# Recurrence chain: the high fp16 halves and the state decay moved from the Vector engine to the Scalar engine, with scratch buffers merged

A Trainium2 kernel in raw Bass, reviewed for correctness before it was run.

## The reference

~~~python
import numpy as np
import jax
import jax.numpy as jnp
def _softmax(x, axis=-1):
    return jax.nn.softmax(x, axis=axis)
def _gelu(x):
    return jax.nn.gelu(x, approximate=True)
def _silu(x):
    return jax.nn.silu(x)
def _sigmoid(x):
    return jax.nn.sigmoid(x)
def _layernorm(x, axis=-1, eps=1e-05):
    m = jnp.mean(x, axis=axis, keepdims=True)
    v = jnp.var(x, axis=axis, keepdims=True)
    return (x - m) / jnp.sqrt(v + eps)
def _scatter_add(tgt, idx, src, axis=0):
    return tgt.at[idx].add(src)
def _segment_sum(src, seg, n):
    return jax.ops.segment_sum(src, seg, n)
kernel_name = 'mk_seq_postln_d1_jaxref_r4_ac0502'
def setup_inputs(seed: int=0):
    np.random.seed(seed)
    _w = jnp.asarray
    def _L0_attn_setup():
        import jax, jax.numpy as jnp
        import numpy as np
        B, L, D, H = (4, 1024, 256, 16)
        LN_EPS = 1e-05
        def _gated_delta_rule(q, k, v, lam, beta, d):
            def step(S, inp):
                k_t, v_t, q_t = inp
                S = lam * S
                u = beta * (v_t - jnp.einsum('kv,k->v', S, k_t))
                S = S + k_t[:, None] * u[None, :]
                o = jnp.einsum('kv,k->v', S, q_t)
                return (S, o)
            def scan_one(k_h, v_h, q_h):
                S0 = jnp.zeros((d, d), dtype=q.dtype)
                _, o = jax.lax.scan(step, S0, (k_h, v_h, q_h))
                return o
            return jax.vmap(scan_one)(k, v, q)
        key = jax.random.key(seed)
        k0, k1 = jax.random.split(key, 2)
        x = jax.random.normal(k0, (B, L, D), dtype=jnp.float32)
        W = jax.random.normal(k1, (D, D), dtype=jnp.float32) / jnp.sqrt(D).astype(jnp.float32)
        ln_gamma = jnp.ones((D,), dtype=jnp.float32)
        ln_beta = jnp.zeros((D,), dtype=jnp.float32)
        eta = jnp.asarray(0.01, dtype=jnp.float32)
        lam_logit = jnp.asarray(np.log(0.99) - np.log(0.01), dtype=jnp.float32)
        return {'x': x, 'W': W, 'ln_gamma': ln_gamma, 'ln_beta': ln_beta, 'eta': eta, 'lam_logit': lam_logit}
    _L0_attn_in = _L0_attn_setup()
    def _L0_ffn_setup():
        import jax, jax.numpy as jnp
        import numpy as np
        DIM = 256
        HIDDEN = 768
        SCALE = 1.0 / 127.0
        def _dequant(w_int, dtype):
            return w_int.astype(dtype) * jnp.asarray(SCALE, dtype)
        key = jax.random.key(seed)
        k_x, k_g, k_u, k_d = jax.random.split(key, 4)
        x = jax.random.normal(k_x, (4, 512, DIM), dtype=jnp.float32)
        w_gate = jax.random.randint(k_g, (HIDDEN, DIM), -127, 128, dtype=jnp.int32)
        w_up = jax.random.randint(k_u, (HIDDEN, DIM), -127, 128, dtype=jnp.int32)
        w_down = jax.random.randint(k_d, (DIM, HIDDEN), -127, 128, dtype=jnp.int32)
        return {'x': x, 'w_gate': w_gate, 'w_up': w_up, 'w_down': w_down}
    _L0_ffn_in = _L0_ffn_setup()
    _d = {'L0_attn_x': _L0_attn_in['x'], 'L0_attn_W': _L0_attn_in['W'], 'L0_attn_ln_gamma': _L0_attn_in['ln_gamma'], 'L0_attn_ln_beta': _L0_attn_in['ln_beta'], 'L0_attn_eta': _L0_attn_in['eta'], 'L0_attn_lam_logit': _L0_attn_in['lam_logit'], 'L0_ffn_w_gate': _L0_ffn_in['w_gate'], 'L0_ffn_w_up': _L0_ffn_in['w_up'], 'L0_ffn_w_down': _L0_ffn_in['w_down']}
    _x0 = _d['L0_attn_x']
    _d['L0_attn_x'] = jax.random.normal(jax.random.fold_in(jax.random.key(seed), 1), (8, 2048, 256), dtype=_x0.dtype)
    del _x0
    return _d
def reference(L0_attn_x, L0_attn_W, L0_attn_ln_gamma, L0_attn_ln_beta, L0_attn_eta, L0_attn_lam_logit, L0_ffn_w_gate, L0_ffn_w_up, L0_ffn_w_down):
    def _L0_attn_ref(x, W, ln_gamma, ln_beta, eta, lam_logit):
        import jax, jax.numpy as jnp
        import numpy as np
        B, L, D, H = (4, 1024, 256, 16)
        LN_EPS = 1e-05
        def _gated_delta_rule(q, k, v, lam, beta, d):
            def step(S, inp):
                k_t, v_t, q_t = inp
                S = lam * S
                u = beta * (v_t - jnp.einsum('kv,k->v', S, k_t))
                S = S + k_t[:, None] * u[None, :]
                o = jnp.einsum('kv,k->v', S, q_t)
                return (S, o)
            def scan_one(k_h, v_h, q_h):
                S0 = jnp.zeros((d, d), dtype=q.dtype)
                _, o = jax.lax.scan(step, S0, (k_h, v_h, q_h))
                return o
            return jax.vmap(scan_one)(k, v, q)
        Bx, Lx, Dx = x.shape
        d = Dx // H
        lam = jax.nn.sigmoid(lam_logit)
        beta = eta * (1.0 - lam) / d
        x_act = jnp.tanh(x)
        static_out = jnp.einsum('bld,ed->ble', x_act, W)
        def to_heads(t):
            return t.reshape(Bx, Lx, H, d).transpose(0, 2, 1, 3).reshape(Bx * H, Lx, d)
        q = to_heads(x_act)
        k = q
        v = to_heads(static_out)
        o = _gated_delta_rule(q, k, v, lam, beta, d)
        o_dyn = o.reshape(Bx, H, Lx, d).transpose(0, 2, 1, 3).reshape(Bx, Lx, Dx)
        y = static_out + o_dyn
        mu = jnp.mean(y, axis=-1, keepdims=True)
        var = jnp.mean(jnp.square(y - mu), axis=-1, keepdims=True)
        return (y - mu) * jax.lax.rsqrt(var + LN_EPS) * ln_gamma + ln_beta
    def _L0_ffn_ref(x, w_gate, w_up, w_down):
        import jax, jax.numpy as jnp
        import numpy as np
        DIM = 256
        HIDDEN = 768
        SCALE = 1.0 / 127.0
        def _dequant(w_int, dtype):
            return w_int.astype(dtype) * jnp.asarray(SCALE, dtype)
        wg = _dequant(w_gate, x.dtype)
        wu = _dequant(w_up, x.dtype)
        wd = _dequant(w_down, x.dtype)
        gate = jnp.einsum('bsd,hd->bsh', x, wg)
        up = jnp.einsum('bsd,hd->bsh', x, wu)
        h = jax.nn.silu(gate) * up
        return jnp.einsum('bsh,dh->bsd', h, wd)
    x = L0_attn_x
    x = _layernorm(x + _L0_attn_ref(x, L0_attn_W, L0_attn_ln_gamma, L0_attn_ln_beta, L0_attn_eta, L0_attn_lam_logit), axis=-1)
    x = _layernorm(x + _L0_ffn_ref(x, L0_ffn_w_gate, L0_ffn_w_up, L0_ffn_w_down), axis=-1)
    return x
_drawn_inputs = setup_inputs
def setup_inputs(seed=0):
    import zlib
    import numpy as np
    out = dict(_drawn_inputs(seed))
    spreads = {'L0_attn_ln_gamma': (1.0, 0.2), 'L0_attn_ln_beta': (0.0, 0.1)}
    factors = {}
    for name, (base, spread) in spreads.items():
        noise = np.random.default_rng([zlib.crc32(name.encode()), seed]).standard_normal(out[name].shape)
        drawn = base * np.exp(spread * noise) if base else spread * noise
        out[name] = jnp.asarray(drawn.astype(out[name].dtype))
    for name, factor in factors.items():
        out[name] = (out[name] * factor).astype(out[name].dtype)
    return out
~~~

## The kernel before

This version passed the check below.

Parts that the change does not touch are left out, as marked.

~~~python
from contextlib import ExitStack
import concourse.bass as bass
from concourse import mybir
F32 = mybir.dt.float32
F16 = mybir.dt.float16
I32 = mybir.dt.int32
ALU = mybir.AluOpType
ACT = mybir.ActivationFunctionType
AX = mybir.AxisListType
P = 128
B, L, D = 8, 2048, 256
H, DH = 16, 16
C = P // B
NW = 4
T = NW * C
NS = L // T
TOK = NW * P
HID = 768
NHT = HID // P
LN_EPS = 1e-5
W_SCALE = 1.0 / 127.0
XS = 2048.0
WS = 1024.0
KS = 4096.0
TS = 256.0
RS = 64.0
SS = 1024.0
HS = 0.25
def build(nc, x, W, ln_gamma, ln_beta, eta, lam_logit, w_gate, w_up, w_down, out):
    ctx = ExitStack()
    with ctx:
        def sb(name, shape, dt=F32):
            return ctx.enter_context(nc.sbuf_tensor(name, shape, dt))
        def sem(name):
            return ctx.enter_context(nc.semaphore(name))
        ident = sb("ident", [P, P])
        ident16 = sb("ident16", [P, P], F16)
        w_t = sb("w_t", [P, 2, 2, D], F16)
        wg_t = sb("wg_t", [P, 2, HID], F16)
        wu_t = sb("wu_t", [P, 2, HID], F16)
        wd_t = sb("wd_t", [P, NHT, D], F16)
        gamma = sb("gamma", [P, D])
        lnb = sb("lnb", [P, D])
        sc = sb("sc", [P, 8])
        ETA, LOGIT, OML, LAM, BETA, NBETA, BETAS, BETAR = range(8)
        powers = sb("powers", [P, C + 1])
        rpowers = sb("rpowers", [P, C])
        step_of = sb("step_of", [P, C])
        ctmp = sb("ctmp", [P, 2, C])
        dcol = sb("dcol", [P, 1])
        kcol = sb("kcol", [P, 1])
        nmask = sb("nmask", [P, C, C])
        mhalf = sb("mhalf", [P, NW])
        minus = sb("minus", [P, NW])
        eps = sb("eps", [P, NW])
        epsq = sb("epsq", [P, NW])
        carrier = sb("carrier", [P, 1])
        xa = sb("xa", [P, NW, D])
        k16 = sb("k16", [P, 2, H, DH, 2, 2], F16)
        nb = sb("nb", [P, 2, NW, H])
        xt = sb("xt", [P, 2, 2, B, C, NW], F16)
        E = [sb(f"e{p}", [P, 2, H, B, C, NW], F16) for p in range(2)]
        gs = sb("gs", [P, H, C, NW])
        gh = sb("gh", [P, C, C, NW])
        xb = gh[:, :, :, :].rearrange("p i j n -> p (i j n)").bitcast(F16)\
            .rearrange("p (z h i n) -> p z h i n", z=2, h=H, i=C)
        tt = sb("tt", [P, C, C, NW])
        tmp = gs[:, 0:C - 1, :, :]
        t16 = gs[:, :, :, :].rearrange("p h j n -> p (h j n)").bitcast(F16)\
            .rearrange("p (z j i n) -> p z j i n", z=2, j=C, i=C)
        tb = sb("tb", [P, 2, H, B, C, NW], F16)
        kb = [sb(f"kb{g}", [P, H, B, DH, 2, 2], F16) for g in range(2)]
        v = sb("v", [P, 2, NW, D])
        S = sb("S", [P, D])
        S16 = sb("S16", [P, 2, D], F16)
        R = sb("R", [P, D])
        R16 = sb("R16", [P, 2, D], F16)
        U16 = sb("U16", [P, 2, 2, D], F16)
        bu = sb("bu", [P, D])
        xr = sb("xr", [P, NW, D])
        st1 = sb("st1", [P, NW, 6])
        mv1 = sb("mv1", [P, NW, 2])
        rs1 = sb("rs1", [P, NW])
        nm1 = sb("nm1", [P, NW])
        st2 = sb("st2", [P, NW, 6])
        mv2 = sb("mv2", [P, NW, 2])
        rs2 = sb("rs2", [P, NW])
        nm2 = sb("nm2", [P, NW])
        st3 = sb("st3", [P, NW, 6])
        mv3 = sb("mv3", [P, NW, 2])
        rs3 = sb("rs3", [P, NW])
        nm3 = sb("nm3", [P, NW])
        x1hi = sb("x1hi", [P, 2, TOK], F16)
        x1lo = sb("x1lo", [P, 2, TOK], F16)
        gate = sb("gate", [P, 2, TOK])
        res = gate[:, :, :].rearrange("p k (n d) -> p (k n) d", d=D)
        hhi = sb("hhi", [P, NHT, TOK], F16)
        hlo = sb("hlo", [P, NHT, TOK], F16)
        sq = hhi[:, 0:4, :].rearrange("p t m -> p (t m)").bitcast(F32)\
            .rearrange("p (n d) -> p n d", n=NW)
        pc = ctx.enter_context(nc.psum_tensor("pc", [P, 512], F32))
        pc2 = pc[:, :].rearrange("p (z d) -> p z d", z=2)
        pf = [ctx.enter_context(nc.psum_tensor(f"pf{i}", [P, 512], F32)) for i in range(2)]
        pg = [ctx.enter_context(nc.psum_tensor(f"pg{i}", [P, 512], F32)) for i in range(2)]
        pu = [ctx.enter_context(nc.psum_tensor(f"pu{i}", [P, 512], F32)) for i in range(2)]
        pd = ctx.enter_context(nc.psum_tensor("pd", [P, 512], F32))
        scr_x = nc.dram_tensor("scr_x", [2, P, 2, B, T], F16).ap()
        scr_g = nc.dram_tensor("scr_g", [B, C, H, T], F32).ap()
        scr_t = nc.dram_tensor("scr_t", [B, H, 2, C, T], F16).ap()
        PER = dict(
# ... lines 111 to 116 left out
            kb0=128, kb1=128,
            kp=4, r1=4, r0=4, rh=4, r=4,
            tp=4, u0=4, uh=4, u=4,
            sl=4, sp=4, s1=4, s0=4, sh=4, s=4,
            y0=4, y1=4, y=4,
            xr=64, xrb=1,
            bs1=4, ba1=4, mm1=1, ve1=1, rs1=1, nm1=1, yn=4, yg=1, res=1,
# ... lines 124 to 126 left out
        SEM = {name: sem("s_" + name) for name in PER}
# ... lines 128 to 133 left out
        s_wt = sem("s_wt")
        def n_of(eng, name, q, k=None):
            k = PER[name] if k is None else k
            if k <= 0:
                q, k = q - 1, k + PER[name]
# ... lines 139 to 143 left out
        PARTS = [(0, 0), (0, 1), (1, 0), (1, 1)]
# ... lines 145 to 151 left out
        def pe_keys_by_state(pe, q, p, w):
            pe.wait_ge(SEM["s"], n_of(pe, "s", q, w))
            pe_products(pe, lambda h, z: E[p][:, z, h, :, :, w].rearrange("p b i -> p (b i)"),
                        S16).then_inc(SEM["kp"], 1)
        def pe_inverse_by_rest(pe, q, w):
            pe.wait_ge(SEM["r"], n_of(pe, "r", q, w + 1))
            if w == 0:
                pe.wait_ge(SEM["tb"], n_of(pe, "tb", q))
            pe_products(pe, lambda h, z: tb[:, z, h, :, :, w].rearrange("p b i -> p (b i)"),
                        R16).then_inc(SEM["tp"], 1)
        def pe_keys_by_update(pe, q, w):
            g = w // 2
# ... lines 164 to 166 left out
            pe_products(pe, lambda h, z: kb[g][:, h, :, :, z, w % 2].rearrange("p b k -> p (b k)"),
                        U16[:, w % 2]).then_inc(SEM["sp"], 1)
        def pe_gram(pe, q, p, g):
            if g == 0:
# ... lines 171 to 217 left out
        def pe_down(pe, q, g, tiles):
# ... lines 219 to 227 left out
            if tiles[-1] == NHT - 1:
                last.then_inc(SEM["dn"], 1)
        def pe_step(pe, s, p, chain=True, front=True, early=True, post=True, tail=True):
            f, a, o_, t_ = s + 1, s + 2, s - 1, s - 2
            if chain:
                pe_keys_by_state(pe, s, p, 0)
            if tail:
                pe_down(pe, t_, 0, range(4))
                pe_down(pe, t_, 1, range(4))
            if front:
                pe_gram(pe, f, 1 - p, 0)
            if chain:
# ... lines 240 to 243 left out
            if chain:
                pe_keys_by_update(pe, s, 0)
            if front:
                pe_gram(pe, f, 1 - p, 1)
            if chain:
                pe_keys_by_state(pe, s, p, 1)
            if front:
                pe_static_out(pe, f, 0)
            if chain:
                pe_inverse_by_rest(pe, s, 1)
            if front:
                pe_static_out(pe, f, 1)
            if chain:
# ... lines 257 to 264 left out
                pe_inverse_by_rest(pe, s, 2)
            if post:
                pe_hidden(pe, o_, 1)
            if chain:
                pe_keys_by_update(pe, s, 2)
            if post:
                pe_hidden(pe, o_, 2)
            if early:
                pe_transpose_keys(pe, a)
            if chain:
                pe_keys_by_state(pe, s, p, 3)
            if post:
                pe_hidden(pe, o_, 3)
            if chain:
                pe_inverse_by_rest(pe, s, 3)
            if post:
                pe_hidden(pe, o_, 4)
            if chain:
                pe_keys_by_update(pe, s, 3)
            if post:
                pe_hidden(pe, o_, 5)
        def dve_split(dve, q, w, src, scale, dst, hi, lo):
            dve.tensor_scalar(dst[:, 0, :], src, scale, None, ALU.mult).then_inc(SEM[hi], 1)
            dve.wait_ge(SEM[hi], n_of(dve, hi, q, w + 1))
            dve.scalar_tensor_tensor(dst[:, 1, :], src, scale, dst[:, 0, :], ALU.mult, ALU.subtract)\
               .then_inc(SEM[lo], 1)
        def dve_rest(dve, q, p, w):
            dve.wait_ge(SEM["kp"], n_of(dve, "kp", q, w + 1))
            if w % 2 == 0:
                dve.wait_ge(SEM["v"], n_of(dve, "v", q, w // 2 + 1))
            dve.scalar_tensor_tensor(R[:, :], pc[:, 0:D], dcol[:, 0:1], v[:, p, w, :],
                                     ALU.mult, ALU.add).then_inc(SEM["r1"], 1)
            dve.wait_ge(SEM["r1"], n_of(dve, "r1", q, w + 1))
            dve.scalar_tensor_tensor(R[:, :], pc[:, D:2 * D], dcol[:, 0:1], R[:, :],
                                     ALU.mult, ALU.add).then_inc(SEM["r0"], 1)
            dve.wait_ge(SEM["r0"], n_of(dve, "r0", q, w + 1))
            dve_split(dve, q, w, R[:, :], RS, R16, "rh", "r")
        def dve_update(dve, q, w):
            dve.wait_ge(SEM["tp"], n_of(dve, "tp", q, w + 1))
            dve.wait_ge(SEM["y0"], n_of(dve, "y0", q, w - 1))
            dve.tensor_reduce(R[:, :], pc[:, :].rearrange("p (z d) -> p d z", z=2), AX.X, ALU.add)\
               .then_inc(SEM["u0"], 1)
            dve.wait_ge(SEM["u0"], n_of(dve, "u0", q, w + 1))
            dve_split(dve, q, w, R[:, :], 1.0 / TS, U16[:, w % 2], "uh", "u")
        def dve_state(dve, q, w):
            dve.wait_ge(SEM["s0"], n_of(dve, "s0", q, w))
            dve.tensor_scalar(S[:, :], S[:, :], powers[:, C:C + 1], None, ALU.mult).then_inc(SEM["sl"], 1)
            dve.wait_ge(SEM["sp"], n_of(dve, "sp", q, w + 1))
            dve.wait_ge(SEM["sl"], n_of(dve, "sl", q, w + 1))
            dve.scalar_tensor_tensor(S[:, :], pc[:, 0:D], sc[:, BETAS:BETAS + 1], S[:, :],
                                     ALU.mult, ALU.add).then_inc(SEM["s1"], 1)
            dve.wait_ge(SEM["s1"], n_of(dve, "s1", q, w + 1))
            dve.scalar_tensor_tensor(S[:, :], pc[:, D:2 * D], sc[:, BETAS:BETAS + 1], S[:, :],
                                     ALU.mult, ALU.add).then_inc(SEM["s0"], 1)
            dve.wait_ge(SEM["s0"], n_of(dve, "s0", q, w + 1))
            dve_split(dve, q, w, S[:, :], SS, S16, "sh", "s")
        def dve_transpose_keys(dve, q):
            for half in range(2):
                src = pf[half][:, :].rearrange("p (n t) -> p t n", n=NW)
                dst = xt[:, half].rearrange("p z b i n -> p z (b i) n")
                dve.wait_ge(SEM["xth"], n_of(dve, "xth", q, half + 1))
                dve.scalar_tensor_tensor(dst[:, 1], src, KS, dst[:, 0], ALU.mult, ALU.subtract)\
                   .then_inc(SEM["xt"], 1)
        def dve_scale_keys(dve, q):
            for g in range(2):
                src = xa[:, 2 * g:2 * g + 2, :].rearrange("p m c -> p c m")
                dst = k16[:, g].rearrange("p h k z m -> p z (h k) m")
                dve.wait_ge(SEM["k16h"], n_of(dve, "k16h", q, g + 1))
                dve.scalar_tensor_tensor(dst[:, 1], src, kcol[:, 0:1], dst[:, 0], ALU.mult, ALU.subtract)\
                   .then_inc(SEM["k16"], 1)
        def dve_key_norms(dve, q, p):
            dve.wait_ge(SEM["y1"], n_of(dve, "y1", q - 2))
            dve.wait_ge(SEM["sq"], n_of(dve, "sq", q))
            dve.tensor_reduce(nb[:, p, :, :], sq.rearrange("p n (h k) -> p n h k", h=H),
                              AX.X, ALU.add).then_inc(SEM["nr"], 1)
            dve.wait_ge(SEM["nr"], n_of(dve, "nr", q))
            dve.tensor_scalar(nb[:, p, :, :], nb[:, p, :, :], sc[:, BETAR:BETAR + 1], -0.5 / RS,
                              ALU.mult, ALU.add).then_inc(SEM["nb"], 1)
        def dve_mask_gram(dve, q):
            dve.wait_ge(SEM["gh"], n_of(dve, "gh", q))
            dve.tensor_tensor(gh[:, :, :, :], gh[:, :, :, :],
                              nmask[:, :, :, None].to_broadcast([P, C, C, NW]), ALU.mult)\
               .then_inc(SEM["tf"], 1)
        def dve_invert(dve, q, cols):
            for j in cols:
# ... lines 350 to 354 left out
                dve.tensor_tensor(tmp[:, m, 0:C - 1 - j, :],
                                  tt[:, m, j:j + 1, :].to_broadcast([P, j, C - 1 - j, NW]),
                                  gh[:, i, j, :][:, None].to_broadcast([P, j, C - 1 - j, NW]), ALU.mult)\
                   .then_inc(SEM["tf"], 1)
                dve.wait_ge(SEM["tf"], n_of(dve, "tf", q, 2 * j))
                dve.tensor_tensor(tt[:, m, i, :], tt[:, m, i, :], tmp[:, m, 0:C - 1 - j, :], ALU.add)\
                   .then_inc(SEM["tf"], 1)
        def dve_store_inverse(dve, q):
            src = tt[:, :, :, :].rearrange("p j i n -> p (j i n)")
            dst = t16[:, :, :, :, :].rearrange("p z j i n -> p z (j i n)")
            dve.wait_ge(SEM["t16h"], n_of(dve, "t16h", q))
            dve.scalar_tensor_tensor(dst[:, 1], src, TS, dst[:, 0], ALU.mult, ALU.subtract)\
               .then_inc(SEM["t16"], 1)
        def dve_load_residual(dve, q):
            dve.wait_ge(SEM["xr"], n_of(dve, "xr", q))
            dve.tensor_tensor(res, res, lnb[:, None, :].to_broadcast([P, NW, D]), ALU.add)\
               .then_inc(SEM["xrb"], 1)
        def dve_statistics(dve, q, z, src, ready, per, st, mv):
            for n in range(NW):
                if n % per == 0:
                    dve.wait_ge(SEM[ready], n_of(dve, ready, q, n // per + 1))
                dve.bn_stats(st[:, n, :], src[:, n, :]).then_inc(SEM[f"bs{z}"], 1)
            dve.wait_ge(SEM[f"nm{z}"], n_of(dve, f"nm{z}", q - 1))
            dve.wait_ge(SEM[f"bs{z}"], n_of(dve, f"bs{z}", q))
# ... lines 379 to 381 left out
        def dve_attention_norm(dve, q, p):
            dve.wait_ge(SEM["yg"], n_of(dve, "yg", q))
            dve.wait_ge(SEM["xrb"], n_of(dve, "xrb", q))
            dve.tensor_tensor(res, res, v[:, p], ALU.add).then_inc(SEM["res"], 1)
        def dve_transpose_x1(dve, q):
            for half in range(2):
                dve.wait_ge(SEM["x1h"], n_of(dve, "x1h", q, half + 1))
                dve.scalar_tensor_tensor(x1lo[:, half, :], pg[half][:, :], XS, x1hi[:, half, :],
                                         ALU.mult, ALU.subtract).then_inc(SEM["x1l"], 1)
        def dve_multiply(dve, q, t):
            k = t % 2
# ... lines 393 to 395 left out
        def dve_add_ffn(dve, q, g):
            bank = (pd, pu[0])[g]
            dve.wait_ge(SEM["dn"], n_of(dve, "dn", q, g + 1))
            dve.scalar_tensor_tensor(xr[:, 2 * g:2 * g + 2, :], bank[:, :].rearrange("p (n d) -> p n d", n=2),
                                     W_SCALE / HS, xr[:, 2 * g:2 * g + 2, :], ALU.mult, ALU.add)\
               .then_inc(SEM["r2"], 1)
        def dve_step(dve, s, p, chain=True, front=True, early=True, post=True, tail=True):
            f, a, o_, t_ = s + 1, s + 2, s - 1, s - 2
            fp, op = 1 - p, 1 - p
# ... lines 405 to 416 left out
            if tail:
                dve_add_ffn(dve, t_, 0)
                dve_add_ffn(dve, t_, 1)
                dve_statistics(dve, t_, 3, xr, "r2", 2, st3, mv3)
            if chain:
                dve_rest(dve, s, p, 1)
            if post:
                dve_attention_norm(dve, o_, op)
                dve_statistics(dve, o_, 2, res, "res", NW, st2, mv2)
            if chain:
                dve_update(dve, s, 1)
            if front:
                dve_scale_keys(dve, f)
            if chain:
                dve_state(dve, s, 1)
            if post:
                dve_transpose_x1(dve, o_)
            if front:
                dve_mask_gram(dve, f)
            if chain:
                dve_rest(dve, s, p, 2)
            if front:
                dve_invert(dve, f, range(1, 5))
                dve_key_norms(dve, f, fp)
            if chain:
                dve_update(dve, s, 2)
            if post:
                dve_multiply(dve, o_, 0)
            if front:
                dve_invert(dve, f, range(5, 8))
            if chain:
                dve_state(dve, s, 2)
            if post:
                dve_multiply(dve, o_, 1)
            if front:
                dve_invert(dve, f, range(8, 11))
            if early:
                dve_transpose_keys(dve, a)
            if chain:
                dve_rest(dve, s, p, 3)
            if post:
                dve_multiply(dve, o_, 2)
            if front:
                dve_invert(dve, f, range(11, C - 1))
            if chain:
                dve_update(dve, s, 3)
            if front:
                dve_store_inverse(dve, f)
            if post:
                dve_multiply(dve, o_, 3)
            if chain:
                dve_state(dve, s, 3)
            if post:
                dve_multiply(dve, o_, 4)
        def act_activate(act, q):
            act.wait_ge(SEM["xin"], n_of(act, "xin", q))
            act.activation(xa[:, :, :], xa[:, :, :], ACT.Tanh).then_inc(SEM["xa"], 1)
        def act_transpose_keys(act, q):
            for half in range(2):
                src = pf[half][:, :].rearrange("p (n t) -> p t n", n=NW)
                dst = xt[:, half].rearrange("p z b i n -> p z (b i) n")
                act.wait_ge(SEM["xtp"], n_of(act, "xtp", q, half + 1))
                if half == 0:
                    act.wait_ge(SEM["vp"], n_of(act, "vp", q - 1))
                    act.wait_ge(SEM["xtd"], n_of(act, "xtd", q - 1))
                act.activation(dst[:, 0], src, ACT.Copy, scale=KS).then_inc(SEM["xth"], 1)
        def act_scale_keys(act, q):
            act.wait_ge(SEM["kb0"], n_of(act, "kb0", q - 1))
            act.wait_ge(SEM["kb1"], n_of(act, "kb1", q - 1))
            for g in range(2):
                src = xa[:, 2 * g:2 * g + 2, :].rearrange("p m c -> p c m")
                dst = k16[:, g].rearrange("p h k z m -> p z (h k) m")
                act.activation(dst[:, 0], src, ACT.Copy, scale=kcol[:, 0:1]).then_inc(SEM["k16h"], 1)
        def act_static_out(act, q, p, g):
            act.wait_ge(SEM["vp"], n_of(act, "vp", q, g + 1))
            if g == 0:
                act.wait_ge(SEM["res"], n_of(act, "res", q - 2))
                act.wait_ge(SEM["out"], n_of(act, "out", q - 3))
            act.activation(v[:, p, 2 * g:2 * g + 2, :], pf[g][:, :].rearrange("p (n d) -> p n d", n=2),
                           ACT.Copy, scale=1.0 / (KS * WS)).then_inc(SEM["v"], 1)
        def act_gram(act, q, g):
            act.wait_ge(SEM["gp"], n_of(act, "gp", q, g + 1))
            if g == 0:
                act.wait_ge(SEM["td"], n_of(act, "td", q - 1))
            act.activation(gs[:, :, :, 2 * g:2 * g + 2].rearrange("p h j n -> p (h j) n"),
                           pf[g][:, :].rearrange("p (n c) -> p c n", n=2),
                           ACT.Copy, scale=1.0 / (KS * KS)).then_inc(SEM["g"], 1)
        def act_mask_gram(act, q):
            act.wait_ge(SEM["tf"], n_of(act, "tf", q, 1))
            act.wait_ge(SEM["t16"], n_of(act, "t16", q - 1))
            act.activation(tt[:, :, :, :], gh[:, :, :, :].rearrange("p i j n -> p j i n"), ACT.Copy)\
               .then_inc(SEM["tc"], 1)
        def act_store_inverse(act, q):
            src = tt[:, :, :, :].rearrange("p j i n -> p (j i n)")
            dst = t16[:, :, :, :, :].rearrange("p z j i n -> p z (j i n)")
            act.wait_ge(SEM["tf"], n_of(act, "tf", q))
            act.wait_ge(SEM["t1"], n_of(act, "t1", q))
            act.activation(dst[:, 0], src, ACT.Copy, scale=TS).then_inc(SEM["t16h"], 1)
        def act_normalise(act, q, z, dst, src, nm, rs, name):
            act.wait_ge(SEM[f"nm{z}"], n_of(act, f"nm{z}", q))
            for n in range(NW):
                act.activation(dst[:, n, :], src[:, n, :], ACT.Identity, bias=nm[:, n:n + 1],
                               scale=rs[:, n:n + 1]).then_inc(SEM[name], 1)
        def act_first_norm(act, q):
            act.wait_ge(SEM["o"], n_of(act, "o", q - 1))
            act_normalise(act, q, 2, xr, res, nm2, rs2, "x1")
        def act_last_norm(act, q, p):
# ... lines 524 to 527 left out
            act_normalise(act, q, 3, v[:, 1 - p], xr, nm3, rs3, "o")
        def act_transpose_x1(act, q):
            for half in range(2):
                act.wait_ge(SEM["x1p"], n_of(act, "x1p", q, half + 1))
                if half == 0:
                    act.wait_ge(SEM["gu"], n_of(act, "gu", q - 1))
                act.activation(x1hi[:, half, :], pg[half][:, :], ACT.Copy, scale=XS).then_inc(SEM["x1h"], 1)
        def act_hidden(act, q, t):
            k = t % 2
            act.wait_ge(SEM["gu"], n_of(act, "gu", q, t + 1))
            act.wait_ge(SEM["hl"], n_of(act, "hl", q, t - 1))
            act.activation(gate[:, k, :], pg[k][:, :], ACT.Silu, scale=W_SCALE / XS).then_inc(SEM["si"], 1)
        def act_multiply(act, q, t):
            act.wait_ge(SEM["h"], n_of(act, "h", q, t + 1))
            if t == 0:
                act.wait_ge(SEM["dn"], n_of(act, "dn", q - 1))
                if not (isinstance(q, int) and q + 2 >= NS):
                    act.wait_ge(SEM["nr"], n_of(act, "nr", q + 2))
            act.activation(hhi[:, t, :], gate[:, t % 2, :], ACT.Copy).then_inc(SEM["hh"], 1)
        def act_step(act, s, p, chain=True, front=True, early=True, post=True, tail=True):
            f, a, o_, t_ = s + 1, s + 2, s - 1, s - 2
            fp, op = 1 - p, 1 - p
            if tail:
                act_multiply(act, t_, NHT - 1)
            if post:
                act_normalise(act, o_, 1, v[:, op], v[:, op], nm1, rs1, "yn")
            if front:
                act_gram(act, f, 0)
                act_gram(act, f, 1)
            if tail:
                act_last_norm(act, t_, p)
            if front:
                act_scale_keys(act, f)
            if post:
                act_first_norm(act, o_)
                act_transpose_x1(act, o_)
            if front:
                act_mask_gram(act, f)
                act_static_out(act, f, fp, 0)
                act_static_out(act, f, fp, 1)
            if post:
                act_hidden(act, o_, 0)
                act_multiply(act, o_, 0)
                act_hidden(act, o_, 1)
            if early:
                act_activate(act, a)
            if post:
                act_multiply(act, o_, 1)
                act_hidden(act, o_, 2)
            if early:
                act_transpose_keys(act, a)
            if post:
                act_multiply(act, o_, 2)
                act_hidden(act, o_, 3)
            if front:
                act_store_inverse(act, f)
            if post:
                act_multiply(act, o_, 3)
                act_hidden(act, o_, 4)
                act_multiply(act, o_, 4)
                act_hidden(act, o_, 5)
        def pool_square(pool, q):
            pool.wait_ge(SEM["xa"], n_of(pool, "xa", q))
            pool.wait_ge(SEM["dn"], n_of(pool, "dn", q - 3))
            pool.wait_ge(SEM["nr"], n_of(pool, "nr", q - 1))
            pool.tensor_tensor(sq, xa[:, :, :], xa[:, :, :], ALU.mult).then_inc(SEM["sq"], 1)
        def pool_unit_diagonal(pool, q):
            pool.wait_ge(SEM["tc"], n_of(pool, "tc", q))
            one = powers[:, 0:1, None].to_broadcast([P, C, NW])
            pool.tensor_tensor(tt[:, :, :, :].rearrange("p j i n -> p (j i) n")[:, 0:C * C:C + 1, :],
                               one, one, ALU.mult).then_inc(SEM["t1"], 1)
        def pool_attention_out(pool, q, p, w):
            pool.wait_ge(SEM["u"], n_of(pool, "u", q, w + 1))
            if w == 0:
                pool.wait_ge(SEM["nb"], n_of(pool, "nb", q))
            pool.wait_ge(SEM["y"], n_of(pool, "y", q, w))
            pool.tensor_tensor(bu[:, :], U16[:, w % 2, 0, :], U16[:, w % 2, 1, :], ALU.add)\
                .then_inc(SEM["y0"], 1)
            pool.wait_ge(SEM["y0"], n_of(pool, "y0", q, w + 1))
            pool.tensor_tensor(bu[:, :].rearrange("p (h d) -> p h d", h=H),
                               bu[:, :].rearrange("p (h d) -> p h d", h=H),
                               nb[:, p, w, :, None].to_broadcast([P, H, DH]), ALU.mult)\
                .then_inc(SEM["y1"], 1)
            pool.wait_ge(SEM["y1"], n_of(pool, "y1", q, w + 1))
            pool.tensor_tensor(v[:, p, w, :], v[:, p, w, :], bu[:, :], ALU.add).then_inc(SEM["y"], 1)
        def pool_statistics(pool, q, z, mv, rs, prev, nm, epsilon):
            pool.wait_ge(SEM[f"ba{z}"], n_of(pool, f"ba{z}", q))
            pool.wait_ge(SEM[prev], n_of(pool, prev, q - 1))
            pool.tensor_tensor(nm[:, :], mv[:, :, 0], minus[:, :], ALU.mult).then_inc(SEM[f"mm{z}"], 1)
            pool.tensor_tensor(rs[:, :], mv[:, :, 1], epsilon[:, :], ALU.add).then_inc(SEM[f"ve{z}"], 1)
            pool.wait_ge(SEM[f"ve{z}"], n_of(pool, f"ve{z}", q))
            pool.tensor_tensor(rs[:, :], rs[:, :], mhalf[:, :], ALU.pow).then_inc(SEM[f"rs{z}"], 1)
# ... lines 620 to 622 left out
        def pool_attention_norm(pool, q, p):
            pool.wait_ge(SEM["yn"], n_of(pool, "yn", q))
            pool.tensor_tensor(v[:, p], v[:, p], gamma[:, None, :].to_broadcast([P, NW, D]), ALU.mult)\
                .then_inc(SEM["yg"], 1)
        def pool_multiply(pool, q, t):
            pool.wait_ge(SEM["hh"], n_of(pool, "hh", q, t + 1))
            pool.tensor_tensor(hlo[:, t, :], gate[:, t % 2, :], hhi[:, t, :], ALU.subtract).then_inc(SEM["hl"], 1)
        def pool_step(pool, s, p, chain=True, front=True, early=True, post=True, tail=True):
            f, a, o_, t_ = s + 1, s + 2, s - 1, s - 2
            op = 1 - p
# ... lines 633 to 640 left out
            if tail:
                pool_statistics(pool, t_, 3, mv3, rs3, "o", nm3, eps)
            if front:
                pool_square(pool, f)
            if post:
# ... lines 646 to 675 left out
        def sp_spread_keys(sp, q, p):
# ... lines 677 to 680 left out
            for b in range(B):
                for z in range(2):
                    sp.dma_start(E[p][DH * b:DH * (b + 1), z, :, b].rearrange("k h i n -> k h (i n)"),
                                 src[:, z, :, b, :]).then_inc(SEM["e"], 16)
        def sp_spread_packed_keys(sp, q):
            src = scr_x.rearrange("f (h k) z b t -> k z (f h) b t", k=DH)
# ... lines 687 to 689 left out
            for b in range(B):
                for z in range(2):
                    sp.dma_start(xb[DH * b:DH * (b + 1), z].rearrange("k h i n -> k h (i n)"),
                                 src[:, z, :, b, :]).then_inc(SEM["e"], 16)
        def sp_store_gram(sp, q):
            sp.wait_ge(SEM["g"], n_of(sp, "g", q))
# ... lines 696 to 712 left out
        def sp_load_inverse(sp, q):
            sp.wait_ge(SEM["td"], n_of(sp, "td", q))
            sp.sem_inc(s_hop, 1)
            sp.wait_ge(SEM["tp"], n_of(sp, "tp", q - 1))
            for b in range(B):
                for z in range(2):
# ... lines 719 to 733 left out
        def sp_store_out(sp, q, p):
            at = first_tokens(sp, q)
            for n in range(NW):
# ... lines 737 to 740 left out
                sp.dma_start(out[:, bass.ds(at[n], C), :], v[:, 1 - p, n, :]).then_inc(SEM["out"], 16)
        def sp_step(sp, s, p, chain=True, front=True, early=True, post=True, tail=True):
            f, a, o_, t_ = s + 1, s + 2, s - 1, s - 2
            if post:
                sp_load_residual(sp, o_)
            if chain:
                sp_load_kb(sp, s, 1)
            if front:
                sp_store_gram(sp, f)
                sp_load_gram(sp, f)
            if tail:
                sp_store_out(sp, t_, p)
            if early:
                sp_load_x(sp, a)
            if front:
                sp_load_kb(sp, f, 0)
            if early:
                sp_store_keys(sp, a)
                sp_spread_keys(sp, a, p)
            if front:
                sp_store_inverse(sp, f)
            if early:
                sp_spread_packed_keys(sp, a)
            if front:
                sp_load_inverse(sp, f)
        def all_steps(eng, step):
            step(eng, -2, 0, chain=False, front=False, post=False, tail=False)
            step(eng, -1, 1, chain=False, post=False, tail=False)
            step(eng, 0, 0, post=False, tail=False)
            step(eng, 1, 1, tail=False)
            with eng.Fori(1, NS // 2 - 1) as i:
                step(eng, i * 2, 0)
                step(eng, i * 2 + 1, 1)
            step(eng, NS - 2, 0, early=False)
            step(eng, NS - 1, 1, front=False, early=False)
            step(eng, NS, 0, chain=False, front=False, early=False)
            step(eng, NS + 1, 1, chain=False, front=False, early=False, post=False)
        as_u32 = lambda a: a.bitcast(mybir.dt.uint32)
        block = ctx.enter_context(nc.Block())
        w_nat = v[:, 0, 0:2, :]
        wg_nat = E[1][:, 0, 0:8].rearrange("p h b i n -> p (h b i n)").bitcast(I32)[:, 0:NHT * D]\
            .rearrange("p (t d) -> p t d", t=NHT)
        wu_nat = E[1][:, 0, 8:16].rearrange("p h b i n -> p (h b i n)").bitcast(I32)[:, 0:NHT * D]\
            .rearrange("p (t d) -> p t d", t=NHT)
        wd_nat = E[1][:, 1, 0:8].rearrange("p h b i n -> p (h b i n)").bitcast(I32)[:, 0:2 * HID]\
            .rearrange("p (t d) -> p t d", t=2)
        wg16 = tb[:, 0, 0:4].rearrange("p h b i n -> p (h b i n)")[:, 0:NHT * D]\
            .rearrange("p (t d) -> p t d", t=NHT)
        wu16 = tb[:, 0, 4:8].rearrange("p h b i n -> p (h b i n)")[:, 0:NHT * D]\
            .rearrange("p (t d) -> p t d", t=NHT)
        wd16 = tb[:, 0, 8:12].rearrange("p h b i n -> p (h b i n)")[:, 0:2 * HID]\
            .rearrange("p (t d) -> p t d", t=2)
        ps16 = [pg[0][:, 0:256].bitcast(F16), pg[1][:, 0:256].bitcast(F16)]
        jobs = []
        for dst, src in ((wg_t, wg16), (wu_t, wu16)):
            for half in range(2):
                for t0 in range(0, NHT, 2):
                    jobs.append(([src[:, t0 + a, half * P:(half + 1) * P] for a in range(2)],
                                 dst[:, half, t0 * P:(t0 + 2) * P]))
        for t in range(NHT):
            jobs.append(([wd16[:, a, t * P:(t + 1) * P] for a in range(2)], wd_t[:, t, :]))
        NJ = len(jobs)
        N_SETUP = 4 + 1 + 8 + 2 * C + 7 + 1 + (C - 1)
        @block.sync
        def _(eng):
            bc = lambda a, n: a.rearrange("(o n) -> o n", o=1).to_broadcast([P, n])
            eng.dma_start(sc[:, ETA:ETA + 1], eta.to_broadcast([P, 1])).then_inc(s_ld, 16)
            eng.dma_start(sc[:, LOGIT:LOGIT + 1], lam_logit.to_broadcast([P, 1])).then_inc(s_ld, 16)
            eng.dma_start(w_nat, W.rearrange("(a p) d -> p a d", p=P)).then_inc(s_ld, 16)
            eng.dma_start(wg_nat, w_gate.rearrange("(t p) d -> p t d", p=P)).then_inc(s_ld, 16)
# ... lines 811 to 839 left out
        def _(eng):
            eng.wait_ge(s_ld, 16 * 8)
            eng.activation(sc[:, OML:OML + 1], sc[:, LOGIT:LOGIT + 1], ACT.Sigmoid, scale=-1.0).then_inc(s_a0, 1)
            all_steps(eng, act_step)
        @block.vector
        def _(eng):
# ... lines 846 to 856 left out
            for j, (_, dst) in enumerate(jobs):
                eng.wait_ge(s_ps, j + 1)
                eng.tensor_copy(dst, ps16[j % 2][:, 0:2 * P]).then_inc(s_wt, 1)
            eng.wait_ge(s_ps, NJ + 1)
            w_ps = pu[0][:, :].rearrange("p (a d) -> p a d", a=2)
# ... lines 862 to 910 left out
_INS = ['L0_attn_x', 'L0_attn_W', 'L0_attn_ln_gamma', 'L0_attn_ln_beta', 'L0_attn_eta', 'L0_attn_lam_logit',
        'L0_ffn_w_gate', 'L0_ffn_w_up', 'L0_ffn_w_down']
def kernel(**inputs):
# ... lines 914 to 918 left out
    for name in _INS:
# ... lines 920 to 923 left out
        args.append(nc.dram_tensor(name, a.shape, mybir.dt.from_np(a.dtype), kind="ExternalInput").ap())
    args.append(nc.dram_tensor("y_out", (B, L, D), F32, kind="ExternalOutput").ap())
# ... lines 926 to 929 left out
~~~

## The change

The change shortens the serial chain of the delta-rule recurrence on the Vector engine. The Scalar engine now rounds the high fp16 half of the rest, update and state operands, for the rest and the state while the Vector engine adds the second PSUM half, and it also applies the per-window decay to `S`. The Vector engine then forms only the low halves. SBUF for the new `Sp` buffer comes from sharing one `bn_stats` buffer and placing setup-only constants inside `gate`.

~~~diff
--- before.py
+++ after.py
@@ -33,9 +33,8 @@
             return ctx.enter_context(nc.sbuf_tensor(name, shape, dt))
         def sem(name):
             return ctx.enter_context(nc.semaphore(name))
         ident = sb("ident", [P, P])
-        ident16 = sb("ident16", [P, P], F16)
         w_t = sb("w_t", [P, 2, 2, D], F16)
         wg_t = sb("wg_t", [P, 2, HID], F16)
         wu_t = sb("wu_t", [P, 2, HID], F16)
         wd_t = sb("wd_t", [P, NHT, D], F16)
@@ -43,11 +42,8 @@
         lnb = sb("lnb", [P, D])
         sc = sb("sc", [P, 8])
         ETA, LOGIT, OML, LAM, BETA, NBETA, BETAS, BETAR = range(8)
         powers = sb("powers", [P, C + 1])
-        rpowers = sb("rpowers", [P, C])
-        step_of = sb("step_of", [P, C])
-        ctmp = sb("ctmp", [P, 2, C])
         dcol = sb("dcol", [P, 1])
         kcol = sb("kcol", [P, 1])
         nmask = sb("nmask", [P, C, C])
         mhalf = sb("mhalf", [P, NW])
@@ -73,21 +69,22 @@
         v = sb("v", [P, 2, NW, D])
         S = sb("S", [P, D])
         S16 = sb("S16", [P, 2, D], F16)
         R = sb("R", [P, D])
+        Sp = sb("Sp", [P, D])
+        Rs = Sp
         R16 = sb("R16", [P, 2, D], F16)
         U16 = sb("U16", [P, 2, 2, D], F16)
         bu = sb("bu", [P, D])
         xr = sb("xr", [P, NW, D])
         st1 = sb("st1", [P, NW, 6])
+        st2 = st3 = st1
         mv1 = sb("mv1", [P, NW, 2])
         rs1 = sb("rs1", [P, NW])
         nm1 = sb("nm1", [P, NW])
-        st2 = sb("st2", [P, NW, 6])
         mv2 = sb("mv2", [P, NW, 2])
         rs2 = sb("rs2", [P, NW])
         nm2 = sb("nm2", [P, NW])
-        st3 = sb("st3", [P, NW, 6])
         mv3 = sb("mv3", [P, NW, 2])
         rs3 = sb("rs3", [P, NW])
         nm3 = sb("nm3", [P, NW])
         x1hi = sb("x1hi", [P, 2, TOK], F16)
@@ -282,43 +279,40 @@
             if chain:
                 pe_keys_by_update(pe, s, 3)
             if post:
                 pe_hidden(pe, o_, 5)
-        def dve_split(dve, q, w, src, scale, dst, hi, lo):
-            dve.tensor_scalar(dst[:, 0, :], src, scale, None, ALU.mult).then_inc(SEM[hi], 1)
-            dve.wait_ge(SEM[hi], n_of(dve, hi, q, w + 1))
-            dve.scalar_tensor_tensor(dst[:, 1, :], src, scale, dst[:, 0, :], ALU.mult, ALU.subtract)\
-               .then_inc(SEM[lo], 1)
         def dve_rest(dve, q, p, w):
             dve.wait_ge(SEM["kp"], n_of(dve, "kp", q, w + 1))
             if w % 2 == 0:
                 dve.wait_ge(SEM["v"], n_of(dve, "v", q, w // 2 + 1))
             dve.scalar_tensor_tensor(R[:, :], pc[:, 0:D], dcol[:, 0:1], v[:, p, w, :],
                                      ALU.mult, ALU.add).then_inc(SEM["r1"], 1)
             dve.wait_ge(SEM["r1"], n_of(dve, "r1", q, w + 1))
-            dve.scalar_tensor_tensor(R[:, :], pc[:, D:2 * D], dcol[:, 0:1], R[:, :],
+            dve.scalar_tensor_tensor(Rs[:, :], pc[:, D:2 * D], dcol[:, 0:1], R[:, :],
                                      ALU.mult, ALU.add).then_inc(SEM["r0"], 1)
             dve.wait_ge(SEM["r0"], n_of(dve, "r0", q, w + 1))
-            dve_split(dve, q, w, R[:, :], RS, R16, "rh", "r")
+            dve.wait_ge(SEM["rh"], n_of(dve, "rh", q, w + 1))
+            dve.scalar_tensor_tensor(R16[:, 1, :], Rs[:, :], RS, R16[:, 0, :], ALU.mult, ALU.subtract)\
+               .then_inc(SEM["r"], 1)
         def dve_update(dve, q, w):
-            dve.wait_ge(SEM["tp"], n_of(dve, "tp", q, w + 1))
-            dve.wait_ge(SEM["y0"], n_of(dve, "y0", q, w - 1))
-            dve.tensor_reduce(R[:, :], pc[:, :].rearrange("p (z d) -> p d z", z=2), AX.X, ALU.add)\
+            dve.wait_ge(SEM["uh"], n_of(dve, "uh", q, w + 1))
+            dve.scalar_tensor_tensor(R[:, :], pc[:, 0:D], 1.0 / TS, U16[:, w % 2, 0, :], ALU.mult, ALU.subtract)\
                .then_inc(SEM["u0"], 1)
             dve.wait_ge(SEM["u0"], n_of(dve, "u0", q, w + 1))
-            dve_split(dve, q, w, R[:, :], 1.0 / TS, U16[:, w % 2], "uh", "u")
+            dve.scalar_tensor_tensor(U16[:, w % 2, 1, :], pc[:, D:2 * D], 1.0 / TS, R[:, :], ALU.mult, ALU.add)\
+               .then_inc(SEM["u"], 1)
         def dve_state(dve, q, w):
-            dve.wait_ge(SEM["s0"], n_of(dve, "s0", q, w))
-            dve.tensor_scalar(S[:, :], S[:, :], powers[:, C:C + 1], None, ALU.mult).then_inc(SEM["sl"], 1)
             dve.wait_ge(SEM["sp"], n_of(dve, "sp", q, w + 1))
             dve.wait_ge(SEM["sl"], n_of(dve, "sl", q, w + 1))
-            dve.scalar_tensor_tensor(S[:, :], pc[:, 0:D], sc[:, BETAS:BETAS + 1], S[:, :],
+            dve.scalar_tensor_tensor(Sp[:, :], pc[:, 0:D], sc[:, BETAS:BETAS + 1], S[:, :],
                                      ALU.mult, ALU.add).then_inc(SEM["s1"], 1)
             dve.wait_ge(SEM["s1"], n_of(dve, "s1", q, w + 1))
-            dve.scalar_tensor_tensor(S[:, :], pc[:, D:2 * D], sc[:, BETAS:BETAS + 1], S[:, :],
+            dve.scalar_tensor_tensor(S[:, :], pc[:, D:2 * D], sc[:, BETAS:BETAS + 1], Sp[:, :],
                                      ALU.mult, ALU.add).then_inc(SEM["s0"], 1)
             dve.wait_ge(SEM["s0"], n_of(dve, "s0", q, w + 1))
-            dve_split(dve, q, w, S[:, :], SS, S16, "sh", "s")
+            dve.wait_ge(SEM["sh"], n_of(dve, "sh", q, w + 1))
+            dve.scalar_tensor_tensor(S16[:, 1, :], S[:, :], SS, S16[:, 0, :], ALU.mult, ALU.subtract)\
+               .then_inc(SEM["s"], 1)
         def dve_transpose_keys(dve, q):
             for half in range(2):
                 src = pf[half][:, :].rearrange("p (n t) -> p t n", n=NW)
                 dst = xt[:, half].rearrange("p z b i n -> p z (b i) n")
@@ -467,8 +461,21 @@
             if chain:
                 dve_state(dve, s, 3)
             if post:
                 dve_multiply(dve, o_, 4)
+        def act_rest(act, q, w):
+            act.wait_ge(SEM["r1"], n_of(act, "r1", q, w + 1))
+            act.activation(R16[:, 0, :], R[:, :], ACT.Copy, scale=RS).then_inc(SEM["rh"], 1)
+        def act_update(act, q, w):
+            act.wait_ge(SEM["tp"], n_of(act, "tp", q, w + 1))
+            act.wait_ge(SEM["y0"], n_of(act, "y0", q, w - 1))
+            act.activation(U16[:, w % 2, 0, :], pc[:, 0:D], ACT.Copy, scale=1.0 / TS).then_inc(SEM["uh"], 1)
+        def act_state(act, q, w):
+            act.wait_ge(SEM["s1"], n_of(act, "s1", q, w + 1))
+            act.activation(S16[:, 0, :], Sp[:, :], ACT.Copy, scale=SS).then_inc(SEM["sh"], 1)
+        def act_decay(act, q, w):
+            act.wait_ge(SEM["s0"], n_of(act, "s0", q, w))
+            act.activation(S[:, :], S[:, :], ACT.Copy, scale=powers[:, C:C + 1]).then_inc(SEM["sl"], 1)
         def act_activate(act, q):
             act.wait_ge(SEM["xin"], n_of(act, "xin", q))
             act.activation(xa[:, :, :], xa[:, :, :], ACT.Tanh).then_inc(SEM["xa"], 1)
         def act_transpose_keys(act, q):
@@ -548,42 +555,75 @@
             f, a, o_, t_ = s + 1, s + 2, s - 1, s - 2
             fp, op = 1 - p, 1 - p
             if tail:
                 act_multiply(act, t_, NHT - 1)
+            if chain:
+                act_decay(act, s, 0)
+                act_rest(act, s, 0)
             if post:
                 act_normalise(act, o_, 1, v[:, op], v[:, op], nm1, rs1, "yn")
             if front:
                 act_gram(act, f, 0)
+            if chain:
+                act_update(act, s, 0)
+                act_state(act, s, 0)
+            if front:
                 act_gram(act, f, 1)
+            if chain:
+                act_decay(act, s, 1)
+                act_rest(act, s, 1)
             if tail:
                 act_last_norm(act, t_, p)
             if front:
                 act_scale_keys(act, f)
-            if post:
-                act_first_norm(act, o_)
-                act_transpose_x1(act, o_)
-            if front:
-                act_mask_gram(act, f)
+            if chain:
+                act_update(act, s, 1)
+            if front:
                 act_static_out(act, f, fp, 0)
                 act_static_out(act, f, fp, 1)
             if post:
+                act_first_norm(act, o_)
+            if chain:
+                act_state(act, s, 1)
+            if post:
+                act_transpose_x1(act, o_)
+            if chain:
+                act_decay(act, s, 2)
+            if front:
+                act_mask_gram(act, f)
+            if chain:
+                act_rest(act, s, 2)
+            if post:
                 act_hidden(act, o_, 0)
+            if chain:
+                act_update(act, s, 2)
+            if post:
                 act_multiply(act, o_, 0)
                 act_hidden(act, o_, 1)
             if early:
                 act_activate(act, a)
+            if chain:
+                act_state(act, s, 2)
+                act_decay(act, s, 3)
             if post:
                 act_multiply(act, o_, 1)
                 act_hidden(act, o_, 2)
             if early:
                 act_transpose_keys(act, a)
+            if chain:
+                act_rest(act, s, 3)
             if post:
                 act_multiply(act, o_, 2)
                 act_hidden(act, o_, 3)
+            if chain:
+                act_update(act, s, 3)
             if front:
                 act_store_inverse(act, f)
             if post:
                 act_multiply(act, o_, 3)
+            if chain:
+                act_state(act, s, 3)
+            if post:
                 act_hidden(act, o_, 4)
                 act_multiply(act, o_, 4)
                 act_hidden(act, o_, 5)
         def pool_square(pool, q):
@@ -774,8 +814,12 @@
             step(eng, NS - 2, 0, early=False)
             step(eng, NS - 1, 1, front=False, early=False)
             step(eng, NS, 0, chain=False, front=False, early=False)
             step(eng, NS + 1, 1, chain=False, front=False, early=False, post=False)
+        ident16 = gate[:, 0, 0:P // 2].bitcast(F16)
+        rpowers = gate[:, 1, 0:C]
+        step_of = gate[:, 1, C:2 * C]
+        ctmp = gate[:, 1, 2 * C:4 * C].rearrange("p (a c) -> p a c", a=2)
         as_u32 = lambda a: a.bitcast(mybir.dt.uint32)
         block = ctx.enter_context(nc.Block())
         w_nat = v[:, 0, 0:2, :]
         wg_nat = E[1][:, 0, 0:8].rearrange("p h b i n -> p (h b i n)").bitcast(I32)[:, 0:NHT * D]\
~~~

## The check

The check is the build for the chip, then a run in the instruction-level simulator with its race detector on. The run must end, and the outputs must be finite and agree with the reference within bounds. The ways it can end:

A. it passes
B. a data race: two accesses to the same memory (SBUF, PSUM or DRAM) that nothing orders, a PSUM bank conflict among them
C. a semaphore race: a wait that different increments can meet, or an increment or clear that is not ordered with a wait and can change what the wait sees
D. deadlock or hang: instructions wait on each other for ever, whether the build finds the cycle, the simulator stops, or the run times out
E. NaN or inf turns up in an output or on the way
F. wrong values: finite, but they differ from the reference by more than the check allows
G. a read of memory that was never written or still holds another tile's data, or an access out of bounds
H. the build refuses the kernel: no space, an operand or instruction that the hardware rules do not allow, or a check of the builder such as low-precision accumulation
I. the chip stops the program with an error

## The review, before the run

The engines run independently, and only semaphores order their accesses (the Trainium skill, "Trainium Architecture — The Big Picture"). The work that moved from DVE to ACT therefore no longer stands behind the waits that DVE had already made, and each of its buffers has to be checked again.

**`S`, the least trusted place.** Its accesses in the steps are now:
- `act_decay(w)` on ACT reads and writes `S` in place (`sl`).
- The `s1` op on DVE reads `S` and writes `Sp`.
- The `s0` op on DVE writes `S`.
- The last op of `dve_state` reads `S`: `dve.scalar_tensor_tensor(S16[:, 1, :], S[:, :], SS, S16[:, 0, :], ...)` (`s`).

The decay waits only on `act.wait_ge(SEM["s0"], n_of(act, "s0", q, w))`. That covers the write of `S` but not the later read, which signals `s`. Before the change the decay followed that read on DVE itself, and `dve_rest` had by then waited on `kp`, which PE raises only after waiting on `s`.

A search for another path on ACT, window 0 to window 1: the order is `act_state(s,0)`, `act_gram(f,1)`, `act_decay(s,1)`.
- `act_state` waits on `s1`, which is before the read.
- `act_gram(f,1)` waits on `gp`. PE issues that gram after `pe_keys_by_update(s,0)` and before `pe_keys_by_state(s,1)`, the first PE instruction to wait on the new `s`.
- So nothing ACT has observed implies `s`.

Window 2 to 3 is tighter still: `act_state(act, s, 2)` is directly followed by `act_decay(act, s, 3)`. Once `sh` and `s0` have arrived, DVE starts reading `S` and ACT starts overwriting it. The first instance is at step 0, `act_decay(0,1)`.

If ACT wins, the low half is computed from 0.99^16 ≈ 0.85 of `S` minus the undecayed high half. `BETA` is about 6e-6, so the output might hide this. The race detector does not depend on that.

**`R`.** ACT reads it after `r1` and signals `rh`. DVE waits on `rh` and `r0` before `dve_update` overwrites it. The read of `R` that signals `u` is followed by PE `sp`, on which `dve_state` waits. Safe.

**`Sp`/`Rs`.** Its readers signal `s0` and `sh`, and DVE waits on both before the next `r0` write. The `Rs` read signals `r`, which leads through PE `tp` to ACT `uh` and back to DVE before `s1` writes again. Safe.

**fp16 halves.** `R16[:, 0]` is rewritten only after ACT has seen the previous `tp`. `S16[:, 0]` is rewritten after `kp` through `r1` and `s1`. `U16` keeps the `y0` wait with count `w - 1`, matching its two slots. Safe.

**Bank `pc`.** ACT reads it only in `act_update`, and DVE waits on `uh` before reading the same bank. PE rewrites it after `u`. No collision.

**Counts.** `rh`, `uh`, `sh`, `sl`, `r1`, `s1` and `s0` are still raised four times per step, once per window, as their `PER` entry of 4 says. Each is raised by one engine.

**Deadlock.** The new ACT order was followed against the visible DVE and PE orders: rest, update and state for windows 0 to 3, interleaved with hidden, multiply, key transposes and inverse storage. No cycle appears. The hidden start of `dve_step` must place the z=1 statistics before `dve_update(s,0)`, and the ACT order fits that.

**Merged scratch.** `st1` to `st3` are used by DVE alone, and between one use and the next DVE passes waits that cover the last `bn_aggr`. The aliases in `gate` (64 fp32 words for `ident16`, 4C words for the others) fit. They appear to be setup-only, and `gate` is first reused in step 1.

**Numerics.** The high half uses only the first PSUM half and the low half takes up the remainder. The signs in `dve_update` are right: pc0/TS − hi, then + pc1/TS.

Chances: A 5%, B 88%, C 1%, D 3%, E 0.5%, F 1%, G 0.5%, H 0.5%, I 0.5%.

Forecast: B

## The result

The version failed with a data race.

~~~text
RaceCondition: Single-core race (core 0)
WRITE(S) without proper synchronization with prior op READ(S) which is DVE instruction #133, but this WRITE is only synchronized with DVE instructions through #132.
Prior Instruction I-2831 : DVE TensorScalarPtr wait:S[s_sh]>=1 out=[dt.float16@S16_set+256:[[512, 128], [1, 256]]] in=[dt.float32@S_set:[[256, 128], [1, 256]], 1024, dt.float16@S16_set:[[512, 128], [1, 256]]] op0=AluOpType.mult reverse0=False op1=AluOpType.subtract reverse1=False apply_transpose=False is_tensor_scalar_addr=False is_scalar_tensor_tensor=True is_tensor_tensor_scan=False negate_second_output=False  update:S[s_s]++1
Current Instruction I-1727 : ACT Activation wait:S[s_s0]>=1 out=[dt.float32@S_set:[[256, 128], [1, 256]]] in=[dt.float32@S_set:[[256, 128], [1, 256]], 0, dt.float32@powers_set+16:[[17, 128], [1, 1]], 0] func=ActivationFunctionType.Copy  update:S[s_sl]++1
~~~

## The repair

A later version passed the same check. Against the failing version:

~~~diff
--- before.py
+++ after.py
@@ -467,19 +467,19 @@
             act.activation(R16[:, 0, :], R[:, :], ACT.Copy, scale=RS).then_inc(SEM["rh"], 1)
         def act_update(act, q, w):
             act.wait_ge(SEM["tp"], n_of(act, "tp", q, w + 1))
             act.wait_ge(SEM["y0"], n_of(act, "y0", q, w - 1))
             act.activation(U16[:, w % 2, 0, :], pc[:, 0:D], ACT.Copy, scale=1.0 / TS).then_inc(SEM["uh"], 1)
         def act_state(act, q, w):
             act.wait_ge(SEM["s1"], n_of(act, "s1", q, w + 1))
             act.activation(S16[:, 0, :], Sp[:, :], ACT.Copy, scale=SS).then_inc(SEM["sh"], 1)
         def act_decay(act, q, w):
-            act.wait_ge(SEM["s0"], n_of(act, "s0", q, w))
+            act.wait_ge(SEM["s"], n_of(act, "s", q, w))
             act.activation(S[:, :], S[:, :], ACT.Copy, scale=powers[:, C:C + 1]).then_inc(SEM["sl"], 1)
         def act_activate(act, q):
             act.wait_ge(SEM["xin"], n_of(act, "xin", q))
             act.activation(xa[:, :, :], xa[:, :, :], ACT.Tanh).then_inc(SEM["xa"], 1)
         def act_transpose_keys(act, q):
             for half in range(2):
                 src = pf[half][:, :].rearrange("p (n t) -> p t n", n=NW)
                 dst = xt[:, half].rearrange("p z b i n -> p z (b i) n")
                 act.wait_ge(SEM["xtp"], n_of(act, "xtp", q, half + 1))
~~~

## Why

**The lines.** `act_decay` rewrites `S` in place on ACT after this wait:

`act.wait_ge(SEM["s0"], n_of(act, "s0", q, w))`

The semaphore `s0` is raised by the DVE op in `dve_state` that writes `S`. One more DVE op follows it and reads `S`:

`dve.scalar_tensor_tensor(S16[:, 1, :], S[:, :], SS, S16[:, 0, :], ALU.mult, ALU.subtract)`

That op raises `s`. Waiting on `s0` therefore orders the decay after the last write of `S`, but not after its last read.

**How the message comes about.** The prior instruction is a DVE op that waits on `s_sh`, reads `S` and `S16`, writes `S16_set+256` (the low half) and raises `s_s`. This is the last op of `dve_state`. The current instruction is an ACT Copy that waits `S[s_s0]>=1`, reads and writes `S`, takes `powers_set+16` as its scale and raises `s_sl`. This is `act_decay`.

The trip can be counted. Steps -2 and -1 run with `chain=False`, so the first increment of `s0` and of `sh` belongs to step 0, window 0. Waits of value 1 then place the read in `dve_state(dve, 0, 0)` and the write in `act_decay(act, 0, 1)`. Part of `n_of` is left out, but the printed value 1 fits this.

The order of events at that point is as follows.
- ACT has run `act_state(act, s, 0)`, which waits on `s1`, and `act_gram(act, f, 1)`, which waits on `gp`.
- DVE raises `s0`, passes its wait on `sh`, and starts to read `S`.
- ACT sees `s0` at 1 and may overwrite `S` at the same time.

The tool says the write is ordered with DVE only "through #132" and the read is #133. The message does not print #132. The op that raises `s0` comes just before the read in `dve_state`, which fits. The message also rules out any hidden ordering through `gp` or another wait.

**Why the earlier version was safe.** The decay was a DVE op inside `dve_state`. `dve_rest` of the same window ran first and waited on `kp`, which PE raises only after its own wait on `s`. Moving the decay to ACT took it off that path and kept only the `s0` wait.

**The repair.** The one changed line is `act.wait_ge(SEM["s"], n_of(act, "s", q, w))`. The op that raises `s` runs after `dve.wait_ge(SEM["s0"], ...)`, so `s` implies both the write and the last DVE read of `S`. This is a cure: it adds the missing order to the program and hides nothing from the detector. The count stays the same, because `s` and `s0` are both raised once per window and both have 4 in `PER`.

It adds no cycle. For `act_decay(w)` with `w` of at least 1, DVE needs `sh` from `act_state(w-1)`, which stands earlier in ACT's order. For `w == 0` the wait concerns the previous step's last window. The passing run agrees.

**Not involved.** `Sp` and its alias `Rs`, the shared `st1`, the constants placed in `gate`, the new arithmetic in `dve_update` and the waits of `act_rest`, `act_update` and `act_state` all stand unchanged in the version that passed.

**Not settled.** The failing run stopped at the first race, so no output values are known. Whether later windows would have raced first under other timing is not run.

## On a chip

It could do harm on a chip: nothing stops ACT from overwriting `S` while DVE reads it, and elements it overtakes would give a low half made from decayed state, so for those elements the two halves of `S16` would add up to the decayed state (times `SS`) instead of the state before the decay. This rests on the code and on the Trainium skill, "Trainium Architecture — The Big Picture", which calls unsynchronised access to the same memory by independent engines a real hazard. Whether ACT wins in practice, and whether the output would leave the bounds, nothing shown tells.

## The review in hindsight

The forecast was right, and so was the cause. The deciding step was to list the accesses to `S` in the steps with the semaphore each raises, and then to note that the wait on `s0` "covers the write of `S` but not the later read, which signals `s`".

The second step that mattered was the search for another path. The review followed ACT from `act_state(s,0)` through `act_gram(f,1)` to `act_decay(s,1)` and checked that PE issues that gram before `pe_keys_by_state(s,1)`, the first PE work to wait on the new `s`. The tool's "only synchronized with DVE instructions through #132" bears this out.

It named the first instance as `act_decay(0,1)`, which matches the printed wait `S[s_s0]>=1`. It also explained what had protected the old code, namely the `kp` wait in `dve_rest`. The buffers it closed as safe (`R`, `Sp`, the fp16 halves, `pc`, the merged scratch) are all unchanged in the version that passed. No real flaw is visible in its trace of the race on `S`.

## What to carry to other kernels

When an in-place update moves to another engine, list all readers of the old value, on every engine, and check that the waits before the update cover each of them as well as the last writer; a wait on the writer's semaphore alone does not cover a reader that comes after it. Program order, and waits that other routines on the old engine had already made, do not move with the instruction. Before calling a pair unordered, follow the new engine's earlier waits for an indirect path. Where a reader itself waits for the writer, one wait on the semaphore that this reader raises covers these two; other readers have to be checked separately.
